# A change to a kernel

A Trainium2 kernel in raw Bass. Each change is traced through the code before it is run; then its result is given, and at the end why.

## The inputs

From the reference program:

~~~python
kernel_name = 'mk_gnn_preln_d4_gnn_r32_2ffb07'
~~~

The reference program's inputs, by name, type and shape:

~~~text
x: float32 [3125, 64]
src: int32 [103125]
dst: int32 [103125]
edge_type_16: int32 [103125]
edge_type_8: int32 [103125]
edge_weight1: float32 [103125, 1]
node_type_4: int32 [3125]
L0_gnn_weight: float32 [8, 64, 64]
L0_gnn_h_bias: float32 [64]
L0_gnn_loop_weight: float32 [64, 64]
L1_gnn_weight: float32 [16, 64, 64]
L2_gnn_weight1: float32 [64, 64]
L2_gnn_weight2: float32 [64, 64]
L3_gnn_Wk: float32 [4, 64, 64]
L3_gnn_Wq: float32 [4, 64, 64]
L3_gnn_Wv: float32 [4, 64, 64]
L3_gnn_Wa: float32 [4, 64, 64]
L3_gnn_rel_att: float32 [4, 8, 16, 16]
L3_gnn_rel_msg: float32 [4, 8, 16, 16]
L3_gnn_rel_pri: float32 [4, 8]
~~~

## The kernel

This version passes the check below. Parts that the changes do not touch are left out, as marked.

~~~python
from contextlib import ExitStack
import concourse.bass as bass
from concourse import mybir
P = 128
F32 = mybir.dt.float32
BF16 = mybir.dt.bfloat16
I32 = mybir.dt.int32
ALU = mybir.AluOpType
ACT = mybir.ActivationFunctionType
AX_X = mybir.AxisListType.X
N = 3125
E = 103125
D = 64
NW = -(-N // P)
# ... lines 15 to 20 stand in the diff
assert T >= EC + NW and T % 32 == 0
REC = 4
RB = 31
assert EC % (2 * RB) == 0
# ... lines 25 to 28 left out
BANK = 512
SCRATCH = 17 * T
ACC_BANKS = -(-NW // WPB)
R0, R1, R3 = 8, 16, 8
NT = 4
H, HS = 4, 16
EPS = 1e-5
FAR = 1.0e30
def acc_at(w):
    return (w // WPB) * BANK + (w % WPB) * AW
class Steps:
    def __init__(self, engine, sem):
        self.engine, self.sem, self.done, self.at, self.per = engine, sem, 0, None, 0
    def after(self, instruction):
        self.then(instruction)
        self.wait()
# ... lines 45 to 47 left out
    def wait(self):
        now = self.done if self.at is None else self.at * self.per + self.done
        self.engine.wait_ge(self.sem, now)
    def enter(self, index, per, first=0):
        self.at, self.per, self.entered = index, per, self.done
        self.done -= first * per
    def leave(self, turns, first=0):
        assert self.done + first * self.per - self.entered == self.per, (self.done, self.entered, self.per)
        self.at, self.done = None, self.entered + self.per * turns
# ... lines 57 to 65 left out
def gnn_kernel(nc, x, src, dst, edge_type_16, edge_type_8, edge_weight1, node_type_4, w0, bias0,
               loop0, w1, w2a, w2b, wk, wq, wv, wa, rel_att, rel_msg, rel_pri, out, layers=4):
    table0 = nc.dram_tensor("table0", [NP * R0, D], F32, kind="Internal").ap()
# ... lines 69 to 71 left out
    records = nc.dram_tensor("records", [T * P, REC], I32, kind="Internal").ap()
    messages = nc.dram_tensor("messages", [T // G3, P, G3 * D], F32, kind="Internal").ap()
    with ExitStack() as ctx:
        def sb(name, shape, dt=F32):
            return ctx.enter_context(nc.sbuf_tensor(name, shape, dt))
        def sem(name):
            return ctx.enter_context(nc.semaphore(name))
        acc = ctx.enter_context(nc.psum_tensor("acc", [P, ACC_BANKS * BANK], F32))
        work = ctx.enter_context(nc.psum_tensor("work", [P, 4 * BANK], F32))
        def bank(i):
            return work[:, i * BANK:(i + 1) * BANK]
        ident = sb("ident", [P, P])
        identb = sb("identb", [P, P], BF16)
        before = sb("before", [P, P])
        ones = sb("ones", [P, P])
        iota = sb("iota", [P, T])
# ... lines 88 to 90 left out
        zeros = sb("zeros", [P, BANK], BF16)
# ... lines 92 to 95 left out
        cs = sb("cs", [P, NW, D])
        stat = sb("stat", [P, 4, NW])
        hist = sb("hist", [P, 2, NW])
        recs = sb("recs", [P, T, REC], I32)
        row8 = sb("row8", [P, T], I32)
        row16 = sb("row16", [P, T], I32)
        local = sb("local", [P, T])
        weight = sb("weight", [P, T])
        winrow = sb("winrow", [P, T])
        acc_off = sb("acc_off", [P, T], I32)
        q_off = sb("q_off", [P, T], I32)
        start_i = sb("start_i", [P, T], I32)
        iota_i = q_off
        digits = sb("digits", [P, 4 * T])
        src_lo, src_hi, dst_lo, dst_hi = (digits[:, i * T:(i + 1) * T] for i in range(4))
        tile_max = digits
        scratch = sb("scratch", [P, SCRATCH])
        spos = [0]
        def cut(n, dt=F32):
            a = scratch[:, spos[0]:spos[0] + n]
            spos[0] += n
            assert spos[0] <= SCRATCH
            return a.bitcast(dt) if dt != F32 else a
        raw_src, raw_dst, raw_t16, raw_t8 = (cut(EC, I32) for _ in range(4))
        raw_w = cut(EC)
        raw_next = cut(EC, I32)
        win_i = cut(EC, I32)
        win = cut(EC)
        isb = cut(EC)
        cum = cum_ = cut(EC)
        picked = cut(EC)
        pos = cut(EC)
        pos_i = cut(EC, I32)
        recs_in = cut(EC * REC, I32).rearrange("p (c r) -> p c r", r=REC)
        far_edges = cut((T - EC) * REC, I32).rearrange("p (c r) -> p c r", r=REC)
# ... lines 131 to 133 left out
        hm = [cut(NP), cut(NP)]
        assert spos[0] <= SCRATCH
        types_i = hm[1].bitcast(I32)
        twice = hm[0].rearrange("p (w c) -> p w c", c=P)
# ... lines 138 to 144 stand in the diff
        cur = sb("cur", [P, 2])
        small = sb("small", [P, 8])
        small_i = sb("small_i", [P, 2], I32)
        geq = sb("geq", [P, T])
        deltab = sb("deltab", [P, P])
        w0_sb = sb("w0_sb", [D + 1, R0, D])
# ... lines 151 to 180 left out
        fwd = scratch[:, 0:T * H]
        change = scratch[:, T * H:T * H + 2 * T].rearrange("p (a t) -> p a t", a=2)
        max_parts = scratch[:, SCRATCH - 3 * T * H // 2:SCRATCH].bitcast(BF16)
        assert 2 * G3 * (P // 2 + P // 2 + P + D + AW) <= SCRATCH - 3 * T * H // 2
# ... lines 185 to 193 left out
        evac = [sb(f"evac{i}", [P, 2 * BANK]) for i in range(2)]
        s_dve, s_pool = sem("s_dve"), sem("s_pool")
        pool_held, pe_held, dve_held, sp_held = (sem(f"{e}_held") for e in ("pool", "pe", "dve", "sp"))
        s_edges = sem("s_edges")
        s_nodes = sem("s_nodes")
# ... lines 199 to 205 left out
        s_off = sem("s_off")
# ... lines 207 to 210 left out
        s_starts = sem("s_starts")
# ... lines 212 to 224 left out
        s_qp, s_qn = sem("s_qp"), sem("s_qn")
        s_outp, s_outx = sem("s_outp"), sem("s_outx")
        block = ctx.enter_context(nc.Block())
# ... lines 228 to 238 stand in the diff
                    self.scal = sem(f"l{n}_scal")
                    self.hots = sem(f"l{n}_hots")
                    self.summed = sem(f"l{n}_summed")
                self.done = sem(f"l{n}_done")
        L = [Layer(n) for n in range(4)]
# ... lines 244 to 263 left out
        HALF_T = T // 2
        W3 = 8 + 3 * H
        NG3 = T // G3
        PAIRS = G3 // 2
        assert NG3 % 2 == 0
        TURNS = T // (2 * G)
# ... lines 270 to 272 left out
        s_taken_acc, s_identb = sem("s_taken_acc"), sem("s_identb")
        s_cat, s_catT, s_catp, s_comb, s_added = sem("s_cat"), sem("s_catT"), sem("s_catp"), sem("s_comb"), sem("s_added")
        def store_table(sp, lay, table, width):
# ... lines 276 to 282 stand in the diff
            sp.dma_start(out[(NW - 1) * P:N, :], xs[0:LASTN, NW - 1, :]).then_inc(s_out, 16)
            sp.wait_ge(s_out, 32)
        def load_group(sp, g):
            _, starts = nc.values_load_multi_w_load_instructions(
                start_i[0:1, bass.ds(g.n * G, G)], engines=[sp.engine], min_val=0, max_val=(T - 1) * P,
                skip_runtime_bounds_check_because="starts are sums of counts of edges")
            for k in range(G):
                sp.dma_start(recs[:, bass.ds(g.n * G + k, 1), :].rearrange("p o r -> p (o r)"),
# ... lines 291 to 296 stand in the diff
            act.wait_ge(s_var, k + 1)
            nc.scalar.activation(stat[:, 2, :], stat[:, 1, :], ACT.Sqrt).then_inc(s_std, 1)
            if k == 2:
                act.wait_ge(s_deg, 1)
                nc.scalar.activation(stat[:, 3, :], hist[:, 0, :], ACT.Sqrt).then_inc(s_degroot, 1)
                nc.scalar.activation(stat[:, 2, :], hist[:, 1, :], ACT.Sqrt).then_inc(s_degroot, 1)
# ... lines 303 to 312 stand in the diff
                    pool.sem_inc(pool_held, 1)
                    for j in range(G):
                        pool.indirect_dma_start(ring[:, h, j, 0:D], None, table,
                                                bass.IndirectOffsetOnAxis(stage_row[h][:, j:j + 1], 0)).then_inc(lay.gathered[h], 16)
        def turn_pe(pe, lay, n_rows, source):
            for w in range(NW):
                if w % 4 == 0 and w >= 8:
                    pe.wait_ge(lay.turned_sb, w // 4 - 1)
                last = nc.tensor.transpose(bank((w // 4) % 2)[0:n_rows, (w % 4) * P:(w % 4 + 1) * P], source(w), ident[:, :])
                if w % 4 == 3 or w == NW - 1:
                    last.then_inc(lay.turned, 1)
        def node_pe(pe, k):
            lay = L[k]
            if k > 0:
                pe.wait_ge(s_taken_acc, k)
            else:
                pe.wait_ge(s_identb, 1)
            for b in range(ACC_BANKS):
                last = nc.tensor.matmul(acc[:, b * BANK:(b + 1) * BANK], identb[:, :], zeros[:, :], start=True, stop=False, skip_group_check=True)
            if k == 2:
                return
            pe.wait_ge(lay.norm, 1)
            turn_pe(pe, lay, D, lambda w: hs[:, w, :])
            wts = (w0_sb, w1_sb)[k]
            R = (R0, R1)[k]
            pe.wait_ge(s_weights, 16 * (5 + R0))
            for w in range(NW):
                pe.wait_ge(lay.turned_sb, w // 4 + 1)
                if w == 0:
                    pe.wait_ge(lay.turned_sb, -(-NW // 4))
                if w >= 2:
                    pe.wait_ge(lay.taken[w % 2], w // 2)
                lhsT = hT[0:D + (k == 0), w * P:(w + 1) * P]
                for c in range(R * D // BANK):
                    last = nc.tensor.matmul(bank((w % 2) * 2 + c), lhsT, wts[:, c * 8:(c + 1) * 8, :].rearrange("i r o -> i (r o)"), start=True, stop=True)
                last.then_inc(lay.made, 1)
                if k == 0:
                    nc.tensor.matmul(acc[:, acc_at(w):acc_at(w) + D], lhsT, loop_sb[:, :], start=False, stop=False, skip_group_check=True)
        def edge_pe(pe, k):
            lay = L[k]
            pe.sem_inc(lay.summed, 2)
            if k < 2:
                pe.wait_ge(lay.taken[0], (NW + 1) // 2)
                nc.tensor.matmul(work[:, 0:BANK], identb[:, :], zeros[:, :], start=True, stop=False, skip_group_check=True)
            with pe.Fori(0, TURNS) as it:
                for h in range(2):
                    at = it * (2 * G) + h * G
                    _, offs_ = nc.values_load_multi_w_load_instructions(
                        acc_off[0:1, bass.ds(at, G)], engines=[pe.engine], min_val=0, max_val=acc_at(NW - 1),
# ... lines 362 to 366 left out
                    for j in range(G):
                        last = nc.tensor.matmul(acc[:, bass.ds(offs_[j], D)], hot[h][:, j, :], ring[:, h, j, 0:D],
                                                start=False, stop=False, skip_group_check=True)
                        if k < 2:
                            last = nc.tensor.matmul(work[:, k * NW:(k + 1) * NW], hotb[h][:, j, :], hot_hi[h][:, j, :],
                                                    start=False, stop=False, skip_group_check=True)
                    last.then_inc(lay.summed, 1)
            for b in range(ACC_BANKS):
                last = nc.tensor.matmul(acc[:, b * BANK:b * BANK + 1], identb[:, :], zeros[:, 0:1], start=False, stop=True, skip_group_check=True)
            last.then_inc(lay.done, 1)
        def combine_pe(pe):
            lay = L[2]
            pe.wait_ge(s_cat, 1)
            for w in range(NW):
                if w >= 2:
                    pe.wait_ge(s_catT, w - 1)
                nc.tensor.transpose(bank(w % 2)[:, 0:P], catn(w), ident[:, :]).then_inc(s_catp, 1)
# ... lines 384 to 386 left out
        def combine_one(pe, w):
# ... lines 388 to 390 left out
            nc.tensor.matmul(bank(2 + w % 2)[:, 0:D], kvT[:, w * P:(w + 1) * P], w2_sb[:, :], start=True, stop=True).then_inc(s_comb, 1)
        cat = scratch[:, 0:NW * P].rearrange("p (w c) -> p w c", c=P)
        def catn(w):
            return cat[:, w, :]
        def norm_dve(dve, steps, k):
            after = steps.after
            def wide(a):
                return a.unsqueeze(2).broadcast_to([P, NW, D])
            after(nc.vector.tensor_reduce(stat[:, 0, :], xs[:, :, :], AX_X, ALU.add))
            after(nc.vector.tensor_scalar(stat[:, 0, :], stat[:, 0, :], 1.0 / D, None, ALU.mult))
            after(nc.vector.tensor_tensor(cs[:, :, :], xs[:, :, :], wide(stat[:, 0, :]), ALU.subtract))
            after(nc.vector.tensor_tensor(hs[:, :, :], cs[:, :, :], cs[:, :, :], ALU.mult))
            after(nc.vector.tensor_reduce(stat[:, 1, :], hs[:, :, :], AX_X, ALU.add))
            after(nc.vector.tensor_scalar(stat[:, 1, :], stat[:, 1, :], 1.0 / D, EPS, ALU.mult, ALU.add))
            dve.sem_inc(s_var, 1)
            dve.wait_ge(s_std, k + 1)
            after(nc.vector.reciprocal(stat[:, 2, :], stat[:, 2, :]))
            after(nc.vector.tensor_tensor(hs[:, :, :], cs[:, :, :], wide(stat[:, 2, :]), ALU.mult))
            after(nc.vector.tensor_scalar(hs[:, :, :], hs[:, :, :], 0.0, None, ALU.max))
            if k < 2:
# ... lines 411 to 432 stand in the diff
                  nc.vector.tensor_scalar(hist[:, :, :].rearrange("p a w -> p (a w)"), hcount[:, :], 1.0, None, ALU.max))
            dve.sem_inc(s_deg, 1)
            dve.wait_ge(s_degroot, 2)
# ... lines 436 to 439 left out
            dve.sem_inc(L[2].norm, 1)
        hcount = sb("hcount", [P, 2 * NW])
        def edge_dve(dve, steps, k):
            lay = L[k]
            rows = (row8, row16, row16)[k]
            with dve.Fori(0, TURNS) as it:
                for h in range(2):
# ... lines 447 to 449 left out
                    if k == 0:
                        dve.wait_ge(s_recs[h], (it + 1) * (16 * G))
                        dve.sem_inc(dve_held, 1)
                        ts = bass.ds(at, G)
# ... lines 454 to 456 left out
                        nc.vector.scalar_tensor_tensor(local[:, ts], winrow[:, ts], -float(P), recs[:, ts, 3], ALU.mult, ALU.add).then_inc(s_unpacked, 1)
                        dve.wait_ge(s_unpacked, it * 2 + (h + 1))
                        dve.sem_inc(dve_held, 1)
                    nc.vector.tensor_copy(stage_row[h][:, 0:G], rows[:, bass.ds(at, G)]).then_inc(lay.staged, 1)
                    if k < 2:
                        nc.vector.tensor_copy(stage_f[h][:, 1, :], weight[:, bass.ds(at, G)])
                        nc.vector.tensor_copy(stage_f[h][:, 2, :], (src_lo, dst_lo)[k][:, bass.ds(at, G)])
                        nc.vector.tensor_copy(stage_f[h][:, 3, :], (src_hi, dst_hi)[k][:, bass.ds(at, G)])
                    nc.vector.tensor_copy(stage_f[h][:, 0, :], local[:, bass.ds(at, G)]).then_inc(lay.scal, 1)
                    dve.wait_ge(lay.scal, it * 2 + (h + 1))
                    for j in range(G):
                        if k < 2:
                            last = nc.vector.tensor_scalar(hot[h][:, j, :], iota[:, 0:P], stage_f[h][:, 0, j:j + 1],
                                                           stage_f[h][:, 1, j:j + 1], ALU.is_equal, ALU.mult)
                            last = nc.vector.tensor_scalar(hotb[h][:, j, :], iotab[:, :], stage_f[h][:, 2, j:j + 1], None, ALU.is_equal)
                        else:
                            last = nc.vector.tensor_scalar(hot[h][:, j, :], iota[:, 0:P], stage_f[h][:, 0, j:j + 1], None, ALU.is_equal)
                    if k < 2:
                        last = nc.vector.tensor_tensor(hot_hi[h][:, :, :], iota[:, 0:NW].unsqueeze(1).broadcast_to([P, G, NW]),
                                                       stage_f[h][:, 3, :].unsqueeze(2).broadcast_to([P, G, NW]), ALU.is_equal)
# ... lines 477 to 480 left out
        def update_dve(dve, steps, k):
            after = steps.after
            lay = L[k]
            if k == 0:
                nc.vector.tensor_copy(hcount[:, 0:NW], work[:, 0:NW])
            if k == 1:
                nc.vector.tensor_copy(hcount[:, NW:2 * NW], work[:, NW:2 * NW])
            for b in range(ACC_BANKS):
                n = min(WPB, NW - WPB * b)
                ws = slice(WPB * b, WPB * b + n)
                a = acc[:, b * BANK:b * BANK + n * AW].rearrange("p (w c) -> p w c", c=AW)[:, :, 0:D]
                if k == 0:
                    ins = nc.vector.tensor_tensor(xs[:, ws, :], xs[:, ws, :], a, ALU.add)
                elif k == 1:
                    ins = nc.vector.scalar_tensor_tensor(xs[:, ws, :], a, 0.0, xs[:, ws, :], ALU.max, ALU.add)
# ... lines 496 to 500 left out
            if k == 2:
                dve.sem_inc(s_cat, 1)
                for w in range(NW):
                    dve.wait_ge(s_catp, w + 1)
                    nc.vector.tensor_copy(kvT[:, w * P:(w + 1) * P], bank(w % 2)[:, 0:P]).then_inc(s_catT, 1)
# ... lines 506 to 508 left out
        def add_combined(dve, steps, w):
            dve.wait_ge(s_comb, w + 1)
            nc.vector.scalar_tensor_tensor(xs[:, w, :], bank(2 + w % 2)[:, 0:D], hist[:, 1, w:w + 1],
                                           xs[:, w, :], ALU.mult, ALU.add).then_inc(s_added, 1)
# ... lines 513 to 519 left out
        def scatter_records(pool):
# ... lines 521 to 527 left out
            for h in range(2):
                pool.wait_ge(s_recout[h], 16 * EC // 2)
        def node3_pe(pe):
# ... lines 531 to 551 left out
            pe.wait_ge(s_kv, -(-NP // BANK))
            pe.wait_ge(s_rel, 1)
            for w in range(NW):
                if w < 2:
                    pe.wait_ge(s_qn, -(-NW // 8))
                else:
                    pe.wait_ge(lay.taken[w % 2], w // 2)
                for c in range(2):
                    last = nc.tensor.matmul(bank((w % 2) * 2 + c), kvT[:, w * P:(w + 1) * P], rel3[:, c * 4:(c + 1) * 4, :].rearrange("i r o -> i (r o)"), start=True, stop=True)
                last.then_inc(lay.made, 1)
# ... lines 562 to 569 left out
        def masked_dve(dve, steps, n):
# ... lines 571 to 574 left out
            for g in range(-(-NW // 4)):
# ... lines 576 to 578 left out
                nc.vector.tensor_copy(hT2[:, g * 4 * P:g * 4 * P + cols], bank(g % 2)[:, 0:cols]).then_inc(lay_sb, 1)
# ... lines 580 to 588 left out
        def node3_dve(dve, steps):
# ... lines 590 to 593 left out
            nc.vector.tensor_copy(attT[:, :, :].rearrange("p r d -> p (r d)"), bank(2)[0:D, :]).then_inc(s_attT, 1)
# ... lines 595 to 602 left out
            for c in range(-(-NP // BANK)):
                n = min(BANK, NP - c * BANK)
                dve.wait_ge(s_kvp, c + 1)
                nc.vector.tensor_copy(kvT[:, c * BANK:c * BANK + n], bank(c % 2)[:, 0:n]).then_inc(s_kv, 1)
# ... lines 607 to 618 left out
        def scores_dve(dve, steps):
            lay = L[3]
            def stage(g):
                nc.vector.tensor_copy(stage_row[g.half][:, 0:G3], row8[:, bass.ds(g.n * G3, G3)]).then_inc(lay.staged, 1)
                nc.vector.tensor_copy(stage_f[g.half][:, 0, 0:G3], local[:, bass.ds(g.n * G3, G3)]).then_inc(P1.scal, 1)
# ... lines 624 to 629 left out
            def back(g, first):
# ... lines 631 to 633 left out
                for j in range(PAIRS):
                    dve.wait_ge(s_mx, g.n * PAIRS + (j + 1))
                    nc.vector.tensor_reduce(max_g[g.half][:, 2 * j:2 * j + 2, :], acc[:, (j % 2) * 2 * BANK:(j % 2 + 1) * 2 * BANK].rearrange("p (g h e) -> p g h e", h=H, e=P), AX_X, ALU.max).then_inc(s_red, 1)
            def step(g, first=False, left=2):
# ... lines 638 to 640 left out
                nc.vector.tensor_tensor(prod[:, :, :], rows3[g.half][:, :, 0:D], bank(1 + g.half).rearrange("p (g d) -> p g d", d=D), ALU.mult).then_inc(P1.used, 1)
# ... lines 642 to 684 left out
        def scores_pe(pe):
            def turn(g, first):
# ... lines 687 to 689 left out
                tp = bank(0).bitcast(BF16).rearrange("p (g e) -> p g e", e=P)
# ... lines 691 to 693 left out
            def pick(g, offsets, first):
# ... lines 695 to 698 left out
                for j in range(G3):
                    for i in range(3):
                        last = nc.tensor.matmul(bank(1 + g.half)[:, j * D:(j + 1) * D], hotT[g.half][:, j, :], q_parts[:, i, bass.ds(offsets[j], D)], start=(i == 0), stop=(i == 2))
                last.then_inc(P1.picked, 1)
            def spread(g, pairs, first):
                pe.wait_ge(s_farm, g.n + 1)
                pe.wait_ge(s_partsT, g.n + 1)
                for j in pairs:
                    if not first or j >= 2:
                        pe.wait_ge(s_red, g.n * PAIRS + (j - 1))
                    for t in (2 * j, 2 * j + 1):
                        o = acc[:, (t % 4) * BANK:(t % 4 + 1) * BANK]
# ... lines 711 to 715 left out
            def step(g, first=False, left=2):
# ... lines 717 to 725 left out
                nc.tensor.transpose(bank(3).bitcast(BF16)[0:3 * G3 * H, 0:P], a_parts[:, :, :].rearrange("p s c -> p (s c)"), identb[:, :]).then_inc(s_partsp, 1)
# ... lines 727 to 730 left out
            for i in range(2):
                pe.wait_ge(L[3].taken[i], (NW + 1 - i) // 2)
# ... lines 733 to 738 left out
        def scores_act(act):
            def turn(g, first):
# ... lines 741 to 744 left out
                nc.scalar.activation(hotT[g.half].rearrange("p g e -> p (g e)"), bank(0).bitcast(BF16), ACT.Copy).then_inc(P1.hotT, 1)
            def step(g, first=False, left=2):
# ... lines 747 to 752 left out
                nc.scalar.activation(partsT[g.half][:, :], bank(3).bitcast(BF16)[0:3 * G3 * H, 0:P], ACT.Copy).then_inc(s_partsT, 1)
# ... lines 754 to 758 left out
        def scores_sp(sp):
            with sp.Fori(0, NG3 // 2) as it:
                for h in range(2):
                    sp.wait_ge(L[3].gathered[h], (it + 1) * (16 * G3))
# ... lines 763 to 770 stand in the diff
                    pool.wait_ge(s_spill[g.half], g.turn * 16)
                pool.sem_inc(pool_held, 1)
                for j in range(G3):
                    pool.indirect_dma_start(rows3[g.half][:, j, :], None, table3,
                                            bass.IndirectOffsetOnAxis(stage_row[g.half][:, j:j + 1], 0)).then_inc(lay.gathered[g.half], 16)
            for h in range(2):
                gather(Group(0, h), True)
            with pool.Fori(1, NG3 // 2) as it:
                for h in range(2):
                    gather(Group(it, h), False)
        def maxima_dve(dve, steps):
# ... lines 782 to 785 left out
            after(nc.vector.tensor_tensor(change[:, 0, 1:T], winrow[:, 1:T], winrow[:, 0:T - 1], ALU.not_equal))
            after(nc.vector.tensor_scalar(change[:, 0, :], change[:, 0, :], -FAR, None, ALU.mult))
            after(nc.vector.tensor_copy(change[:, 1, 0:T - 1], change[:, 0, 1:T]))
            tm = tile_max.rearrange("p (t h) -> p t h", h=H)
            fm = fwd.rearrange("p (t h) -> p t h", h=H)
            for h in range(H):
                after(nc.vector.tensor_tensor_scan(fm[:, :, h], change[:, 0, :], tm[:, :, h], -FAR, ALU.add, ALU.max))
            for h in range(H):
                after(nc.vector.tensor_tensor_scan(tm[:, ::-1, h], change[:, 1, ::-1], fm[:, ::-1, h], -FAR, ALU.add, ALU.max))
# ... lines 795 to 801 left out
        def sums_dve(dve, steps):
            def front(g, first):
# ... lines 804 to 807 left out
                nc.vector.tensor_copy(stage_f[g.half][:, 0, 0:G3], local[:, bass.ds(g.n * G3, G3)]).then_inc(P2.scal, 1)
                dve.wait_ge(P2.scal, g.n + 1)
                for j in range(G3):
                    last = nc.vector.tensor_scalar(hot3b[g.half][:, j, :], iotab[:, :], stage_f[g.half][:, 0, j:j + 1], None, ALU.is_equal)
                last.then_inc(P2.hots, 1)
            def difference(g):
                dve.wait_ge(P2.picked, g.n + 1)
                nc.vector.tensor_reduce(max_e[:, :], bank(2 + g.half)[:, 0:3 * G3 * H].rearrange("p (g s h) -> p g h s", s=3, h=H), AX_X, ALU.add).then_inc(P2.used, 1)
                dve.wait_ge(P2.used, g.n + 1)
                nc.vector.tensor_tensor(diff[g.half][:, :], score[:, bass.ds(g.n * (G3 * H), G3 * H)], max_e[:, :], ALU.subtract).then_inc(s_diff, 1)
# ... lines 818 to 834 left out
            dve.wait_ge(L[3].done, 1)
        def sums_pe(pe):
            pe.wait_ge(s_red, T // 2)
            for b in range(ACC_BANKS):
                last = nc.tensor.matmul(acc[:, b * BANK:(b + 1) * BANK], identb[:, :], zeros[:, :], start=True, stop=False, skip_group_check=True)
# ... lines 840 to 878 left out
            last.then_inc(L[3].done, 1)
        def sums_act(act):
            def turn(g, first):
# ... lines 882 to 884 left out
                nc.scalar.activation(hotT[g.half].rearrange("p g e -> p (g e)"), bank(g.half).bitcast(BF16), ACT.Copy).then_inc(P2.hotT, 1)
            def widen(g, first):
# ... lines 887 to 889 left out
                nc.scalar.activation(hot3[g.half].rearrange("p g e -> p (g e)"), hot3b[g.half].rearrange("p g e -> p (g e)"), ACT.Copy).then_inc(s_hot3, 1)
# ... lines 891 to 906 left out
        def sums_sp(sp):
            def load(g):
                sp.dma_start(msg_in[g.half].rearrange("p g d -> p (g d)"), messages[bass.ds(g.n, 1)].rearrange("o p c -> p (o c)")).then_inc(s_msg_in[g.half], 16)
# ... lines 910 to 912 left out
            with sp.Fori(1, NG3 // 2) as it:
# ... lines 914 to 917 left out
        def output3_dve(dve, steps):
            after = steps.after
            dve.sem_inc(s_free3, 1)
            for b in range(ACC_BANKS):
                n = min(WPB, NW - WPB * b)
                ws = slice(WPB * b, WPB * b + n)
                a = acc[:, b * BANK:b * BANK + n * AW].rearrange("p (w c) -> p w c", c=AW)
                nc.vector.tensor_scalar(den[:, ws, :], a[:, :, D:AW], 1.0e-30, None, ALU.max)
                after(nc.vector.tensor_copy(cs[:, ws, :], a[:, :, 0:D]))
            after(nc.vector.reciprocal(den[:, :, :], den[:, :, :]))
            after(nc.vector.tensor_tensor(hs[:, :, :].rearrange("p w (h d) -> p (w h) d", d=HS), cs[:, :, :].rearrange("p w (h d) -> p (w h) d", d=HS),
# ... lines 929 to 932 left out
            for g in range(-(-NW // 8)):
                n = min(8, NW - 8 * g)
                dve.wait_ge(s_outp, g + 1)
                nc.vector.tensor_tensor(xs[:, 8 * g:8 * g + n, :], xs[:, 8 * g:8 * g + n, :], bank(2 + g % 2)[:, 0:n * D].rearrange("p (w d) -> p w d", d=D), ALU.add).then_inc(s_outx, 1)
# ... lines 937 to 942 left out
        class Turned2:
            turned, turned_sb = turned3[1]
        s_twice2 = sem("s_twice2")
        def load_offsets(pe, table, g, most, groups):
            _, offsets = nc.values_load_multi_w_load_instructions(
                table[0:1, bass.ds(g.n * G3, groups * G3)], engines=[pe.engine], min_val=0, max_val=most,
                skip_runtime_bounds_check_because="tiles' windows are below NW")
            return offsets
        def pipeline(engine, step, steps=None, per=0):
# ... lines 952 to 954 left out
            with engine.Fori(1, turns - 1) as it:
                if steps:
                    steps.enter(it, per, 1)
                step(Group(it, 0))
                step(Group(it, 1))
                if steps:
                    steps.leave(turns - 2, 1)
# ... lines 962 to 964 left out
        def _(sp):
            sp.wait_ge(s_clear, 1)
            for a, b in ((dst, raw_dst), (src, raw_src), (edge_type_8, raw_t8),
                         (edge_type_16, raw_t16), (edge_weight1.rearrange("e o -> (e o)"), raw_w)):
                sp.dma_start(b[0:P - 1, :], a[0:(P - 1) * EC].rearrange("(p c) -> p c", c=EC)).then_inc(s_edges, 16)
# ... lines 970 to 980 stand in the diff
                    sp.sem_inc(sp_held, 1)
                    load_group(sp, Group(it, h))
            if layers > 1:
                store_table(sp, L[1], table1, R1 * D)
            if layers > 2:
                sp.wait_ge(L[2].norm, 1)
                sp.dma_start(table2.rearrange("(w p) d -> p w d", p=P), hs[:, :, :]).then_inc(L[2].stored[0], 16)
            if layers > 3:
# ... lines 989 to 992 left out
                store_table(sp, L[3], table3, R3 * 2 * D)
# ... lines 994 to 999 left out
        def _(act):
            act.wait_ge(s_clear, 2)
            act.dma_start(xs[:, 0:NW - 1, :], x[0:(NW - 1) * P, :].rearrange("(w p) d -> p w d", p=P)).then_inc(s_nodes, 16)
            act.dma_start(xs[0:LASTN, NW - 1, :], x[(NW - 1) * P:N, :]).then_inc(s_nodes, 16)
# ... lines 1004 to 1006 left out
            for r in range(R0):
# ... lines 1008 to 1011 left out
            for i in range(2):
                rows = slice(i * D, (i + 1) * D)
                for weights, o, cols in ((wk, wkv_sb, slice(0, D)), (wv, wkv_sb, slice(D, P)), (wq, wq_sb, slice(0, D)), (wa, wa_sb, slice(0, D))):
                    act.dma_start(o[rows, :, cols], weights.rearrange("(j i) r c -> i r j c", i=2)[i]).then_inc(s_weights3, 16)
            for h in range(H):
                rows = slice(h * HS, (h + 1) * HS)
                act.dma_start(att[rows, :, h * HS:(h + 1) * HS], rel_att[h].rearrange("r d o -> d r o")).then_inc(s_weights3, 16)
                act.dma_start(rel3[D + h * HS:D + (h + 1) * HS, :, D + h * HS:D + (h + 1) * HS], rel_msg[h].rearrange("r d o -> d r o")).then_inc(s_weights3, 16)
                act.dma_start(pri[rows, :], rel_pri[h].partition_broadcast(HS)).then_inc(s_weights3, 16)
            for k in range(min(layers, 4)):
                node_act(act, k)
            if layers > 3:
# ... lines 1024 to 1026 left out
        def _(pool):
            pool.iota(iota_i[:, :], [[1, T]], base=0, channel_multiplier=0).then_inc(s_pool, 1)
            pool.iota(part_i[:, :], [[0, 1]], base=0, channel_multiplier=1).then_inc(s_pool, 1)
            pool.memset(ident[:, :], 0.0).then_inc(s_pool, 1)
            pool.memset(before[:, :], 0.0).then_inc(s_pool, 1)
            pool.memset(ones[:, :], 1.0).then_inc(s_pool, 1)
# ... lines 1033 to 1041 left out
            pool.affine_select(out=before[:, :], in_=before[:, :], compare_op=ALU.is_ge, fill=1.0,
# ... lines 1043 to 1045 left out
            pool.dma_start(records[EC * P:T * P, :].rearrange("(p c) r -> p (c r)", p=P),
# ... lines 1047 to 1051 left out
            with pool.Else():
                pool.dma_start(records[0:EC * P, :].rearrange("(p c) r -> p (c r)", p=P), recs_in[:, :, :].rearrange("p c r -> p (c r)")).then_inc(s_copied, 16)
# ... lines 1054 to 1056 left out
            for k in range(min(layers, 3)):
                gather_rows(pool, k)
            if layers > 3:
                scores_pool(pool)
# ... lines 1061 to 1070 stand in the diff
            pe.wait_ge(s_geq, 1)
            for c in range(2):
                cols = slice(c * HALF_T, (c + 1) * HALF_T)
# ... lines 1074 to 1081 stand in the diff
            if layers > 3:
                node3_pe(pe)
                scores_pe(pe)
                sums_pe(pe)
                output3_pe(pe)
# ... lines 1087 to 1106 stand in the diff
            after = steps.after
            dve.wait_ge(s_const, 1)
            after(nc.vector.tensor_copy(iota[:, :], iota_i[:, :]))
            after(nc.vector.tensor_copy(part[:, :], part_i[:, :]))
            after(nc.vector.tensor_copy(iotab[:, :], iota[:, 0:P]))
            after(nc.vector.tensor_copy(identb[:, :], ident[:, :]))
            after(nc.vector.memset(minus_far[:, :], -FAR))
            after(nc.vector.tensor_scalar(half[:, 0:1], part[:, :], float(D), None, ALU.is_ge))
            after(nc.vector.tensor_scalar(half[:, 1:2], half[:, 0:1], 2.0, None, ALU.add))
            K = G3 * H
# ... lines 1117 to 1122 stand in the diff
            after(nc.vector.tensor_scalar(win_i, raw_dst, 7, None, ALU.arith_shift_right))
            after(nc.vector.tensor_copy(win, win_i))
            nc.vector.scalar_tensor_tensor(recs_in[:, :, 0], raw_src, float(R0), raw_t8, ALU.mult, ALU.add)
            nc.vector.scalar_tensor_tensor(recs_in[:, :, 1], raw_src, float(R1), raw_t16, ALU.mult, ALU.add)
            nc.vector.tensor_copy(recs_in[:, :, 2].bitcast(F32), raw_w)
            after(nc.vector.tensor_copy(recs_in[:, :, 3], raw_dst))
            after(nc.vector.tensor_copy(dst_hi[:, 0:EC], win))
            after(nc.vector.tensor_scalar(pos_i, raw_dst, P - 1, None, ALU.bitwise_and))
            after(nc.vector.tensor_copy(dst_lo[:, 0:EC], pos_i))
            after(nc.vector.tensor_scalar(pos_i, raw_src, P - 1, None, ALU.bitwise_and))
            after(nc.vector.tensor_copy(src_lo[:, 0:EC], pos_i))
            after(nc.vector.tensor_scalar(pos_i, raw_src, 7, None, ALU.arith_shift_right))
# ... lines 1135 to 1146 stand in the diff
            nc.vector.tensor_copy(falls_i[:, :], work[0:1, BANK + 8:BANK + 9]).then_inc(s_falls, 1)
            after(nc.vector.tensor_copy(small[0:NB, 0:1], work[0:NB, BANK:BANK + 1]))
            after(nc.vector.tensor_scalar(small_i[0:NB, 0:1], small[0:NB, 0:1], float(P - 1), None, ALU.add))
            after(nc.vector.tensor_scalar(small_i[0:NB, 1:2], small_i[0:NB, 0:1], 7, None, ALU.arith_shift_right))
            after(nc.vector.tensor_copy(small[0:NB, 1:2], small_i[0:NB, 1:2]))
            dve.sem_inc(s_cnt, 1)
            after(nc.vector.scalar_tensor_tensor(small[0:NB, 4:5], small[0:NB, 1:2], -float(P), small[0:NB, 0:1], ALU.mult, ALU.add))
            dve.wait_ge(s_tiles, 1)
            after(nc.vector.tensor_tensor(offs[:, :], offs[:, :], work[:, 2 * BANK:2 * BANK + NB], ALU.add))
            after(nc.vector.tensor_tensor(small[0:NB, 2:3], small[0:NB, 1:2], work[0:NB, 3 * BANK:3 * BANK + 1], ALU.add))
            after(nc.vector.tensor_scalar(geq[0:NB, :], iota[0:NB, :], small[0:NB, 2:3], None, ALU.is_ge))
            nc.vector.tensor_scalar(deltab[:, :], part[:, 0:1].broadcast_to([P, P]), float(NW - 1), None, ALU.is_lt)
            after(nc.vector.tensor_scalar(small[:, 5:6], part[:, :], float(NW - 1), None, ALU.is_lt))
            after(nc.vector.tensor_tensor(small[0:NB, 4:5], small[0:NB, 4:5], small[0:NB, 5:6], ALU.mult))
            dve.sem_inc(s_geq, 1)
            dve.wait_ge(s_win, 1)
            for c in range(2):
                cols = slice(c * HALF_T, (c + 1) * HALF_T)
                nc.vector.tensor_copy(winrow[:, cols], work[:, c * BANK:c * BANK + HALF_T])
                after(nc.vector.scalar_tensor_tensor(geq[:, cols], iota[:, cols], float(P), work[:, (2 + c) * BANK:(2 + c) * BANK + HALF_T], ALU.mult, ALU.add))
            after(nc.vector.tensor_copy(start_i[:, :], geq[:, :]))
            dve.sem_inc(s_starts, 1)
            after(nc.vector.tensor_scalar(geq[:, :], winrow[:, :], float(AW), None, ALU.mult))
            for b in range(1, ACC_BANKS):
                after(nc.vector.tensor_scalar(local[:, :], winrow[:, :], float(WPB * b), float(BANK - WPB * AW), ALU.is_ge, ALU.mult))
                after(nc.vector.tensor_tensor(geq[:, :], geq[:, :], local[:, :], ALU.add))
            after(nc.vector.tensor_copy(acc_off[:, :], geq[:, :]))
            after(nc.vector.tensor_scalar(q_off[:, :], winrow[:, :], float(D), None, ALU.mult))
            dve.wait_ge(s_falls, 1)
            with dve.If(read_falls(dve) > 0):
                rank = Steps(dve, s_rank)
                rank.after(nc.vector.memset(pos, -1.0))
                with dve.Fori(0, NB) as b:
                    rank.enter(b, 6)
                    rank.after(nc.vector.tensor_copy(cur[:, 0:1], iota[:, bass.ds(b, 1)]))
                    rank.after(nc.vector.tensor_copy(cur[:, 1:2], offs[:, bass.ds(b, 1)]))
                    rank.after(nc.vector.tensor_scalar(isb, win, cur[:, 0:1], None, ALU.is_equal))
                    rank.after(nc.vector.tensor_tensor_scan(cum, isb, isb, cur[:, 1:2], ALU.add, ALU.bypass))
                    rank.after(nc.vector.tensor_tensor(picked, isb, cum, ALU.mult))
                    rank.after(nc.vector.tensor_tensor(pos, pos, picked, ALU.add))
                    rank.leave(NB)
# ... lines 1188 to 1191 left out
                    dve.sem_inc(s_recst, 1)
                with dve.Fori(1, EC // (2 * RB)) as it:
                    for h in range(2):
                        dve.wait_ge(s_recout[h], it * (16 * RB))
# ... lines 1196 to 1204 stand in the diff
                if k < 2:
                    table_dve(dve, steps, k)
                else:
                    degrees_dve(dve, steps)
                edge_dve(dve, steps, k)
                update_dve(dve, steps, k)
            if layers > 3:
# ... lines 1212 to 1221 left out
def kernel(**inputs):
# ... lines 1223 to 1233 left out
    gnn_kernel(nc, *args, out, layers=LAYERS)
    r = _run(nc, [arrays], core_ids=[0])
    return r.results[0]["out_0_dram"]
~~~

## The check

Each version is built for the chip and then run in the instruction-level simulator with its race detector on. The run must end, and the outputs must be finite and agree with the reference within bounds. A version can fail by a data race, a semaphore race, a deadlock, NaN or inf, wrong values, a read of memory that it has not written, or a refusal by the build. The simulator fills memory that was never written with NaN and refuses most reads of bytes that still belong to an earlier tile.

## Change 1, to the kernel above

~~~diff
--- before.py
+++ after.py
@@ -15,6 +15,7 @@
 NP = NW * P
 NB = NW + 1
 EC = -(-E // P)
+CB = -(-NB // 7) * 7
 LASTP = E - (P - 1) * EC
 LASTN = N - (NW - 1) * P
 T = 832
@@ -138,7 +139,8 @@
         kvT = sb("kvT", [P, NP])
         q_parts = sb("q_parts", [P, 3, NW * D], BF16)
         hT = kvT
-        totals = sb("totals", [P, NB])
+        totals = sb("totals", [P, CB])
+        buckets = sb("buckets", [P, 7])
         falls = sb("falls", [P, 1])
         falls_i = sb("falls_i", [1, 1], I32)
         offs = sb("offs", [P, NB])
@@ -228,11 +230,12 @@
         class Layer:
             def __init__(self, n):
                 self.norm = sem(f"l{n}_norm")
-                self.turned = sem(f"l{n}_turned")
-                self.turned_sb = sem(f"l{n}_turned_sb")
-                self.made = sem(f"l{n}_made")
-                self.taken = [sem(f"l{n}_taken{i}") for i in range(2)]
-                self.stored = [sem(f"l{n}_stored{i}") for i in range(2)]
+                if n != 2:
+                    self.turned = sem(f"l{n}_turned")
+                    self.turned_sb = sem(f"l{n}_turned_sb")
+                    self.made = sem(f"l{n}_made")
+                    self.taken = [sem(f"l{n}_taken{i}") for i in range(2)]
+                self.stored = [sem(f"l{n}_stored{i}") for i in range(1 if n == 2 else 4)]
                 self.staged = sem(f"l{n}_staged")
                 self.gathered = [sem(f"l{n}_gathered{i}") for i in range(2)]
                 if n < 3:
@@ -276,7 +279,14 @@
             rows = table.rearrange("(w p r) d -> w p (r d)", p=P, r=width // table.shape[1])
             for w in range(NW):
                 sp.wait_ge(lay.taken[w % 2], w // 2 + 1)
-                sp.dma_start(rows[w], evac[w % 2][:, 0:width]).then_inc(lay.stored[w % 2], 16)
+                sp.dma_start(rows[w], piece(w, width)).then_inc(lay.stored[w % 4], 16)
+        def piece(w, width):
+            if width == R0 * D:
+                return evac[w % 2][:, w // 2 % 2 * width:(w // 2 % 2 + 1) * width]
+            return (evac[0][:, :], evac[1][:, :], cs[:, :, :].rearrange("p w d -> p (w d)")[:, 0:width], scratch[:, SCRATCH - width:SCRATCH])[w % 4]
+        def wait_stored(engine, lay):
+            for i in range(4):
+                engine.wait_ge(lay.stored[i], 16 * ((NW + 3 - i) // 4))
         def finish(sp):
             sp.wait_ge(s_final, 1)
             sp.dma_start(out[0:(NW - 1) * P, :].rearrange("(w p) d -> p w d", p=P), xs[:, 0:NW - 1, :]).then_inc(s_out, 16)
@@ -291,6 +301,11 @@
                              records[bass.ds(starts[k], P), :]).then_inc(s_recs[g.half], 16)
         def node_act(act, k):
             roots_act(act, k)
+            if k == 0:
+                for g in range(-(-NW // 4)):
+                    n = min(4, NW - 4 * g) * P
+                    act.wait_ge(L[0].turned, g + 1)
+                    nc.scalar.activation(hT[0:D, g * 4 * P:g * 4 * P + n], bank(g % 2)[0:D, 0:n], ACT.Copy).then_inc(L[0].turned_sb, 1)
             if k != 2:
                 take_table(act, L[k], 1, (R0 * D, R1 * D, 0, R3 * 2 * D)[k])
         def roots_act(act, k):
@@ -303,10 +318,10 @@
         def gather_rows(pool, k):
             lay = L[k]
             table = (table0, table1, table2)[k]
-            for i in range(2):
-                n = 1 if k == 2 else (NW + 1 - i) // 2
-                if k != 2 or i == 0:
-                    pool.wait_ge(lay.stored[i], 16 * n)
+            if k == 2:
+                pool.wait_ge(lay.stored[0], 16)
+            else:
+                wait_stored(pool, lay)
             with pool.Fori(0, TURNS) as it:
                 for h in range(2):
                     pool.wait_ge(lay.staged, it * 2 + (h + 1))
@@ -411,22 +426,26 @@
                 dve.sem_inc(L[k].norm, 1)
         def table_dve(dve, steps, k):
             lay = L[k]
+            if k == 0:
+                return
             for g in range(-(-NW // 4)):
                 n = min(4, NW - 4 * g) * P
                 dve.wait_ge(lay.turned, g + 1)
                 nc.vector.tensor_copy(hT[0:D, g * 4 * P:g * 4 * P + n], bank(g % 2)[0:D, 0:n]).then_inc(lay.turned_sb, 1)
             take_table(dve, lay, 0, (R0, R1)[k] * D)
         def take_table(engine, lay, parity, width):
-            for w in range(parity, NW, 2):
+            for w in range(NW):
+                if w % 2 != parity and lay is not L[0]:
+                    continue
                 engine.wait_ge(lay.made, w + 1)
-                if w >= 2:
-                    engine.wait_ge(lay.stored[parity], 16 * (w // 2))
-                o = evac[parity][:, 0:width]
-                i = work[:, parity * 2 * BANK:parity * 2 * BANK + width]
+                if w >= 4:
+                    engine.wait_ge(lay.stored[w % 4], 16 * (w // 4))
+                o = piece(w, width)
+                i = work[:, w % 2 * 2 * BANK:w % 2 * 2 * BANK + width]
                 if parity == 0:
                     nc.vector.tensor_copy(o, i).then_inc(lay.taken[0], 1)
                 else:
-                    nc.scalar.activation(o, i, ACT.Copy).then_inc(lay.taken[1], 1)
+                    nc.scalar.activation(o, i, ACT.Copy).then_inc(lay.taken[w % 2], 1)
         def degrees_dve(dve, steps):
             after = steps.after
             after(nc.vector.tensor_scalar(hist[:, :, :].rearrange("p a w -> p (a w)"), work[:, 2 * NW:4 * NW], 1.0, None, ALU.max) if False else
@@ -763,8 +782,7 @@
                     sp.dma_start(messages[bass.ds(it * 2 + h, 1)].rearrange("o p (g d) -> p (o g) d", d=D), rows3[h][:, :, D:2 * D]).then_inc(s_spill[h], 16)
         def scores_pool(pool):
             lay = L[3]
-            for i in range(2):
-                pool.wait_ge(lay.stored[i], 16 * ((NW + 1 - i) // 2))
+            wait_stored(pool, lay)
             def gather(g, first):
                 pool.wait_ge(lay.staged, g.n + 1)
                 if not first:
@@ -970,11 +988,11 @@
                 sp.dma_start(b[P - 1:P, 0:LASTP], a[(P - 1) * EC:E].rearrange("(p c) -> p c", p=1)).then_inc(s_edges, 16)
             sp.dma_start(raw_next[0:P - 1, :], dst[1:(P - 1) * EC + 1].rearrange("(p c) -> p c", c=EC)).then_inc(s_edges, 16)
             sp.dma_start(raw_next[P - 1:P, 0:LASTP - 1], dst[(P - 1) * EC + 1:E].rearrange("(p c) -> p c", p=1)).then_inc(s_edges, 16)
+            store_table(sp, L[0], table0, R0 * D)
             sp.wait_ge(s_starts, 1)
             sp.wait_ge(s_sorted, 1)
             for h in range(2):
                 load_group(sp, Group(0, h))
-            store_table(sp, L[0], table0, R0 * D)
             with sp.Fori(1, TURNS) as it:
                 for h in range(2):
                     sp.wait_ge(s_recs[h], it * (16 * G))
@@ -1061,10 +1079,13 @@
         @block.tensor
         def _(pe):
             pe.wait_ge(s_const, 1)
+            node_pe(pe, 0)
+            for i in range(2):
+                pe.wait_ge(L[0].taken[i], (NW + 1 - i) // 2)
             pe.wait_ge(s_totals, 1)
-            nc.tensor.matmul(work[:, 0:NB], before[:, :], totals[:, :], start=True, stop=True)
+            nc.tensor.matmul(work[:, 0:NB], before[:, :], totals[:, 0:NB], start=True, stop=True)
             nc.tensor.matmul(work[0:1, BANK + 8:BANK + 9], falls[:, :], ones[:, 0:1], start=True, stop=True)
-            nc.tensor.matmul(work[0:NB, BANK:BANK + 1], totals[:, :], ones[:, 0:1], start=True, stop=True).then_inc(s_off, 1)
+            nc.tensor.matmul(work[0:NB, BANK:BANK + 1], totals[:, 0:NB], ones[:, 0:1], start=True, stop=True).then_inc(s_off, 1)
             pe.wait_ge(s_cnt, 1)
             nc.tensor.matmul(work[:, 2 * BANK:2 * BANK + NB], small[0:NB, 0:1].broadcast_to([NB, P]), before[0:NB, 0:NB], start=True, stop=True)
             nc.tensor.matmul(work[0:NB, 3 * BANK:3 * BANK + 1], before[0:NB, 0:NB], small[0:NB, 1:2], start=True, stop=True).then_inc(s_tiles, 1)
@@ -1074,8 +1095,10 @@
                 nc.tensor.matmul(work[:, c * BANK:c * BANK + HALF_T], deltab[0:NW, 0:P], geq[0:NW, cols], start=True, stop=True)
                 last = nc.tensor.matmul(work[:, (2 + c) * BANK:(2 + c) * BANK + HALF_T], small[0:NW, 4:5].broadcast_to([NW, P]), geq[0:NW, cols], start=True, stop=True)
             last.then_inc(s_win, 1)
+            pe.wait_ge(s_starts, 1)
             for k in range(min(layers, 3)):
-                node_pe(pe, k)
+                if k > 0:
+                    node_pe(pe, k)
                 edge_pe(pe, k)
             if layers > 2:
                 combine_pe(pe)
@@ -1087,20 +1110,20 @@
         @block.vector
         def _(dve):
             steps = Steps(dve, s_dve)
-            dve.memset(raw_dst, NW * P).then_inc(s_dve, 1)
-            dve.memset(raw_next, NW * P).then_inc(s_dve, 1)
+            dve.memset(raw_dst[:, LASTP:EC], NW * P).then_inc(s_dve, 1)
+            dve.memset(raw_next[:, LASTP - 1:EC], NW * P).then_inc(s_dve, 1)
             for a in (raw_src, raw_t8, raw_t16):
-                dve.memset(a, 0).then_inc(s_dve, 1)
-            dve.memset(raw_w, 0.0).then_inc(s_dve, 1)
+                dve.memset(a[:, LASTP:EC], 0).then_inc(s_dve, 1)
+            dve.memset(raw_w[:, LASTP:EC], 0.0).then_inc(s_dve, 1)
             dve.wait_ge(s_dve, 6)
             dve.sem_inc(s_clear, 1)
             dve.memset(xs[:, NW - 1, :], 0.0).then_inc(s_dve, 1)
             dve.memset(loop_sb[D:D + 1, :], 0.0).then_inc(s_dve, 1)
             dve.memset(hT[D:D + 1, :], 1.0).then_inc(s_dve, 1)
-            dve.memset(src_hi[:, :], -1.0).then_inc(s_dve, 1)
-            dve.memset(src_lo[:, :], 0.0).then_inc(s_dve, 1)
-            dve.memset(dst_hi[:, :], -1.0).then_inc(s_dve, 1)
-            dve.memset(dst_lo[:, :], 0.0).then_inc(s_dve, 1)
+            dve.memset(src_hi[:, EC:T], -1.0).then_inc(s_dve, 1)
+            dve.memset(src_lo[:, EC:T], 0.0).then_inc(s_dve, 1)
+            dve.memset(dst_hi[:, EC:T], -1.0).then_inc(s_dve, 1)
+            dve.memset(dst_lo[:, EC:T], 0.0).then_inc(s_dve, 1)
             dve.wait_ge(s_dve, 13)
             dve.sem_inc(s_clear, 1)
             steps.done = 13
@@ -1117,6 +1140,8 @@
             after(nc.vector.tensor_tensor(sel[:, :], ident[0:3 * K, 0:K], ident[0:3 * K, K:2 * K], ALU.add))
             after(nc.vector.tensor_tensor(sel[:, :], sel[:, :], ident[0:3 * K, 2 * K:3 * K], ALU.add))
             dve.sem_inc(s_identb, 1)
+            dve.wait_ge(s_nodes, 32)
+            norm_dve(dve, steps, 0)
             dve.wait_ge(s_edges, 16 * 12)
             after(nc.vector.tensor_tensor(isb, raw_dst, raw_next, ALU.is_gt))
             after(nc.vector.tensor_reduce(falls[:, :], isb, AX_X, ALU.add))
@@ -1135,12 +1160,12 @@
             after(nc.vector.tensor_copy(src_hi[:, 0:EC], pos_i))
             after(nc.vector.tensor_scalar(isb, win, float(NW), 1000.0, ALU.is_equal, ALU.mult))
             after(nc.vector.tensor_tensor(src_hi[:, 0:EC], src_hi[:, 0:EC], isb, ALU.add))
-            with dve.Fori(0, NB) as b:
-                steps.enter(b, 3)
-                after(nc.vector.tensor_copy(cur[:, 0:1], iota[:, bass.ds(b, 1)]))
-                after(nc.vector.tensor_scalar(isb, win, cur[:, 0:1], None, ALU.is_equal))
-                after(nc.vector.tensor_reduce(totals[:, bass.ds(b, 1)], isb, AX_X, ALU.add))
-                steps.leave(NB)
+            with dve.Fori(0, CB // 7) as i:
+                steps.enter(i, 8)
+                after(nc.vector.tensor_copy(buckets[:, :], iota[:, bass.ds(i * 7, 7)]))
+                for j in range(7):
+                    after(nc.vector.tensor_scalar(isb, win, buckets[:, j:j + 1], None, ALU.is_equal, ALU.add, accum_out=totals[:, bass.ds(i * 7 + j, 1)]))
+                steps.leave(CB // 7)
             dve.sem_inc(s_totals, 1)
             dve.wait_ge(s_off, 1)
             after(nc.vector.tensor_copy(offs[:, :], work[:, 0:NB]))
@@ -1196,9 +1221,6 @@
                         dve.sem_inc(dve_held, 1)
                         nc.vector.tensor_copy(stage_row[h][:, :], pos_i[:, bass.ds(it * (2 * RB) + h * RB, RB)])
                         nc.vector.tensor_copy(stage_rec[h][:, :, :], recs_in[:, bass.ds(it * (2 * RB) + h * RB, RB), :]).then_inc(s_recst, 1)
-            if layers > 0:
-                dve.wait_ge(s_nodes, 32)
-                norm_dve(dve, steps, 0)
             for k in range(min(layers, 3)):
                 if k > 0:
                     norm_dve(dve, steps, k)
~~~

### Trace

1. Hunks in order.
 - CB added, rounding NB up to a multiple of 7.
 - `totals` widened to CB; `buckets` [P, 7] added.
 - Layer semaphores: layer 2 loses turned, turned_sb, made and both taken; `stored` becomes 4, or 1 for layer 2.
 - `store_table`, `piece`, `wait_stored`: four staging pieces in evac, cs and the scratch tail.
 - `node_act`: ACT now evacuates the layer-0 transposes into hT.
 - `gather_rows`, `scores_pool`: new stored waits.
 - `table_dve`, `take_table`: ACT takes all 25 layer-0 windows.
 - SP: the layer-0 store moves ahead of the s_starts wait.
 - PE: `node_pe(pe, 0)` moves to the front, with taken waits after it and `pe.wait_ge(s_starts, 1)` before the layer loop.
 - DVE: narrower memsets, norm 0 moved early, the histogram loop rewritten with `accum_out`, and the old norm 0 block removed.

2. Constants: NW = 25, NP = 3200, NB = 26, CB = 28, EC = 806, LASTP = 103125 - 127*806 = 763, T = 832. The semaphore count changes by -5 (layer 2's five) and by +5 (stored goes from 8 to 13), so it is level. The new SBUF is 9 fp32 per partition, which is small.

3. Layer-0 pieces: the width is 512, so `evac[w % 2][:, w // 2 % 2 * width:...]` gives four disjoint halves. At w=4 the wait is stored[0] >= 16, at w=13 it is stored[1] >= 48 (windows 1, 5, 9), and at w=24 it is stored[0] >= 96 (windows 0 to 20). `wait_stored` asks for 7, 6, 6, 6 stores, which are the real counts. Each stored semaphore has at most one DMA in flight, because the piece is refilled only after its full count. This closes.

4. Wider pieces: the width is 1024; cs has 1600 columns and the scratch tail is 13120 to 14143. In layer 1 DVE takes w%4 = 2 into cs and ACT takes w%4 = 3 into the tail. Could norm 2 overwrite cs during a store? Pool gathers only after `wait_stored`, the edges follow the gathers, and `lay.done` follows the edges, so that is ordered. The tail overlaps recs_in and far_edges, whose reads precede the `records` loads of layer 0. Layouts in the lines left out (131-133, 151-180) cannot be checked, and nothing printed contradicts them.

5. Layer-0 handshakes. PE transposes groups 0 to 6 into banks 0 and 1; at w=8 it waits turned_sb >= 1, at w=24 turned_sb >= 5. ACT waits turned >= g+1 and increments turned_sb up to 7, and PE then waits for 7 before the first table matmul. Window w uses bank 0 or 2. ACT reads `work[:, w % 2 * 2 * BANK:...]` after made >= w+1 and increments taken[w%2], reaching 13 and 12. PE waits for both counts before the totals matmuls reuse banks 0 to 3. No collision and no cycle: ACT needs s_var, which DVE raises after s_nodes, and those DMAs are issued by ACT before node_act.

6. Memsets. raw_dst columns 763:806 are cleared; the DMAs then write partitions 0 to 126 fully and partition 127 up to 763. raw_next has the boundary 762, matching `LASTP - 1`. The digits columns 0:806 are written by the later copies. All bytes have a writer. Row 64 of hT is set before s_identb, so PE sees it.

7. Histogram loop: 4 trips of 1 + 7 = 8 `after` calls, which matches `steps.enter(i, 8)`. The last trip covers buckets 21 to 27; win reaches 25, so 26 and 27 count zero. `totals[:, 0:NB]` is what PE reads. The ADD accumulator of the 0/1 compare gives the count. A tensor_scalar with an accumulator output is a form the Trainium skill (PSUM — Partial Sum Buffer) names. This closes.

8. Which waits went with the moved norm 0? Previously DVE ran norm 0 after the offset tables and the rank branch, and PE's `pe.wait_ge(lay.norm, 1)` in node_pe 0 stood before edge_pe 0. That wait thereby ordered PE behind every earlier DVE write. Now L[0].norm is raised before the edge preparation. Its only stand-in is `pe.wait_ge(s_starts, 1)`.

9. Does s_starts cover bank reuse? DVE reads work banks 0 to 3 into winrow and geq, then copies start_i, then runs `dve.sem_inc(s_starts, 1)`. PE's zeroing matmul on bank 0 in edge_pe follows that. The bank reuse closes.

10. Does s_starts cover acc_off? After `dve.sem_inc(s_starts, 1)` DVE still runs `tensor_scalar(geq[:, :], winrow[:, :], float(AW), ...)`, then two `after` operations for each b in 1..ACC_BANKS-1, and only then `after(nc.vector.tensor_copy(acc_off[:, :], geq[:, :]))`. So acc_off is written strictly after the increment that PE waits on.

11. PE side after s_starts: k=0 skips node_pe, and edge_pe does `pe.sem_inc(lay.summed, 2)`, a taken[0] >= 13 wait already met in step 5, one zeroing matmul, then enters Fori. The first statements with it=0, h=0 are `at = ...` and the load of `acc_off[0:1, bass.ds(at, G)]`. No wait sits between. The left-out lines 362-366 come after the load, so a wait on hots or gathered there cannot hold back the first trip's read. The Trainium skill (The Big Picture) says the engines run in parallel and synchronize only through semaphores.

12. Timing: DVE has several 832-column operations, each with its own semaphore round trip, before acc_off. PE has one matmul, and its register load comes almost at once. The read and the write are unordered in any schedule, and here the read very likely comes first, on bytes no instruction has written. Later trips sit behind DVE's edge work and are ordered.

13. Others that leaned on the old position: SP's start_i read waits on s_starts, which follows the start_i copy. Pool waits on staged, which comes from edge_dve after all the tables. DVE's own reads are in program order with waits. Only PE's acc_off read is exposed.

14. Forecast: the certain fault is PE's acc_off load against DVE's acc_off copy, with no semaphore between them. It can also surface as an unwritten read, since the load is likely first, or as bad offsets. The race detector sees an unordered read and write of the same SBUF bytes, so a data race is the expected report.

Verdict before the run: it fails with a data race (chance of passing: 7 in 100).

### Result

The version read memory that it had not written, or went out of bounds.

~~~text
RuntimeError: Attempt to read data for sbuf tensor acc_off (id: 28) accessed memory that's uninitialized
~~~

## Trying a fix

Step 10 found this fault, and step 11 its reader. The message names `acc_off`, id 28, as uninitialized: PE's load in `edge_pe` precedes DVE's copy. The repair makes `s_starts` cover both `start_i` and `acc_off`: the increment moves behind the second copy.

~~~diff
--- before.py
+++ after.py
@@ -1191,5 +1191,4 @@
                 after(nc.vector.scalar_tensor_tensor(geq[:, cols], iota[:, cols], float(P), work[:, (2 + c) * BANK:(2 + c) * BANK + HALF_T], ALU.mult, ALU.add))
             after(nc.vector.tensor_copy(start_i[:, :], geq[:, :]))
-            dve.sem_inc(s_starts, 1)
             after(nc.vector.tensor_scalar(geq[:, :], winrow[:, :], float(AW), None, ALU.mult))
             for b in range(1, ACC_BANKS):
@@ -1197,4 +1196,5 @@
                 after(nc.vector.tensor_tensor(geq[:, :], geq[:, :], local[:, :], ALU.add))
             after(nc.vector.tensor_copy(acc_off[:, :], geq[:, :]))
+            dve.sem_inc(s_starts, 1)
             after(nc.vector.tensor_scalar(q_off[:, :], winrow[:, :], float(D), None, ALU.mult))
             dve.wait_ge(s_falls, 1)
~~~

The `after` on the `acc_off` copy waits for its completion before DVE raises `s_starts`, so PE's load follows the write. The count stays 1, and SP's wait still covers `start_i`. The moved-over DVE lines wait only on DVE's own steps, so no cycle arises. The remaining risk is a fault the early stop hid, such as the scratch tail used as a table piece beside left-out layouts. A pass is likely. Chance of passing: 85 in 100.

The patched version passed the check.

The run confirms that raising `s_starts` after the `acc_off` copy makes the version pass; the patched version was not run on a chip. The patch cures the fault. It gives up a possible overlap: SP's `start_i` load now also waits for the `acc_off` work. A separate semaphore for `acc_off` would keep that overlap. No hunk was tested alone.

## Why change 1 failed

A semaphore vouches only for writes completed before its increment; later work in the same DVE stream is not covered. In the kernel before the change, `pe.wait_ge(lay.norm, 1)` in `node_pe(pe, 0)` protected the load, because `norm_dve(dve, steps, 0)` stood behind the table work. The Trainium skill (The Big Picture) has engines synchronize only through semaphores, so on a chip PE could take stale offsets as PSUM addresses. That outcome is not run.

The trace in hindsight. Steps 8 to 13 reached the cause; the slip is in step 14, "a data race is the expected report". Step 12 had already said that the read "very likely comes first, on bytes no instruction has written". `acc_off` has one printed writer, and the check lists a read of unwritten memory as a failure of its own. With several 832-column DVE operations ahead of the write and one matmul ahead of the read, that report was to be ranked first. Step 14 named it as a possibility, but ranked the race detector's report above it; that the detector can see the pair does not show that its report comes before the unwritten read.

To carry over. When work that carried a wait is moved earlier, list every buffer that wait covered and check that each read of one still comes after a wait on an increment that stands after the writes it needs; one increment for all of them or several will do. Where the early read likely runs before a buffer's first write, forecast an uninitialized read before a data race.
